# Rescheduling of the input projections, gate-bank seeding and input-buffer hand-over in a three-gate recurrent kernel

A Trainium2 kernel in raw Bass, reviewed for correctness before it was run.

## The reference

~~~python
import numpy as np
import jax
import jax.numpy as jnp
def _softmax(x, axis=-1):
    return jax.nn.softmax(x, axis=axis)
def _gelu(x):
    return jax.nn.gelu(x, approximate=True)
def _silu(x):
    return jax.nn.silu(x)
def _sigmoid(x):
    return jax.nn.sigmoid(x)
def _layernorm(x, axis=-1, eps=1e-05):
    m = jnp.mean(x, axis=axis, keepdims=True)
    v = jnp.var(x, axis=axis, keepdims=True)
    return (x - m) / jnp.sqrt(v + eps)
def _scatter_add(tgt, idx, src, axis=0):
    return tgt.at[idx].add(src)
def _segment_sum(src, seg, n):
    return jax.ops.segment_sum(src, seg, n)
kernel_name = 'mk_cond_resid_d2_seqx_r4_c43050'
def setup_inputs(seed: int=0):
    np.random.seed(seed)
    _w = jnp.asarray
    def _rec_inputs():
        import jax
        import jax.numpy as jnp
        _rk = jax.random.key(seed)
        x = -0.000125 + 0.9999 * jax.random.normal(jax.random.fold_in(_rk, 1), (64, 64, 256), jnp.float32)
        _lenS = 64 - jax.random.randint(jax.random.fold_in(_rk, 7), (64,), 0, max(1, 64 // 4) + 1, jnp.int32)
        _lenS2 = 64 - jax.random.randint(jax.random.fold_in(_rk, 8), (64,), 0, max(1, 64 // 4) + 1, jnp.int32)
        cond_1024 = 0.00782532 + 1.00527 * jax.random.normal(jax.random.fold_in(_rk, 11), (64, 256), jnp.float32)
        return (x, cond_1024)
    x, cond_1024 = _rec_inputs()
    def _L0_cond_setup():
        import jax, jax.numpy as jnp
        import numpy as np
        B, S, D = (8, 1024, 256)
        H = 16
        HD = D // H
        ACT_DIM = 256
        key = jax.random.key(seed)
        ks = jax.random.split(key, 10)
        s = 0.02
        return {'hidden_states': jax.random.normal(ks[0], (B, S, D), jnp.float32), 'activation': jax.random.normal(ks[1], (B, ACT_DIM), jnp.float32), 'W_q': jax.random.normal(ks[2], (D, D), jnp.float32) * s, 'b_q': jnp.zeros((D,), jnp.float32), 'W_kv': jax.random.normal(ks[3], (ACT_DIM, 2 * D), jnp.float32) * s, 'b_kv': jnp.zeros((2 * D,), jnp.float32), 'no_op_k': jax.random.normal(ks[4], (1, H, 1, HD), jnp.float32) * s, 'no_op_v': jax.random.normal(ks[5], (1, H, 1, HD), jnp.float32) * s, 'W_proj': jax.random.normal(ks[6], (D, D), jnp.float32) * s, 'b_proj': jnp.zeros((D,), jnp.float32)}
    _L0_cond_all = _L0_cond_setup()
    _L0_cond_in = {k: v for k, v in _L0_cond_all.items() if k in ('W_q', 'b_q', 'W_kv', 'b_kv', 'no_op_k', 'no_op_v', 'W_proj', 'b_proj')}
    del _L0_cond_all
    def _L1_cond_setup():
        import jax, jax.numpy as jnp
        import numpy as np
        B, T, D_IN, V_IN, E = (64, 128, 256, 256, 256)
        key = jax.random.key(seed)
        ks = jax.random.split(key, 16)
        s = 0.01
        return {'video': jax.random.normal(ks[0], (B, V_IN), jnp.float32), 'seq': jax.random.normal(ks[1], (B, T, D_IN), jnp.float32), 'W_z': jax.random.normal(ks[2], (D_IN, E), jnp.float32) * s, 'U_z': jax.random.normal(ks[3], (E, E), jnp.float32) * s, 'C_z': jax.random.normal(ks[4], (V_IN, E), jnp.float32) * s, 'b_z': jnp.zeros((E,), jnp.float32), 'W_r': jax.random.normal(ks[5], (D_IN, E), jnp.float32) * s, 'U_r': jax.random.normal(ks[6], (E, E), jnp.float32) * s, 'C_r': jax.random.normal(ks[7], (V_IN, E), jnp.float32) * s, 'b_r': jnp.zeros((E,), jnp.float32), 'W': jax.random.normal(ks[8], (D_IN, E), jnp.float32) * s, 'U': jax.random.normal(ks[9], (E, E), jnp.float32) * s, 'C': jax.random.normal(ks[10], (V_IN, E), jnp.float32) * s, 'b': jnp.zeros((E,), jnp.float32)}
    _L1_cond_all = _L1_cond_setup()
    _L1_cond_in = {k: v for k, v in _L1_cond_all.items() if k in ('W_z', 'U_z', 'C_z', 'b_z', 'W_r', 'U_r', 'C_r', 'b_r', 'W', 'U', 'C', 'b')}
    del _L1_cond_all
    return {'x': x, 'cond_1024': cond_1024, 'L0_cond_W_q': _L0_cond_in['W_q'], 'L0_cond_b_q': _L0_cond_in['b_q'], 'L0_cond_W_kv': _L0_cond_in['W_kv'], 'L0_cond_b_kv': _L0_cond_in['b_kv'], 'L0_cond_no_op_k': _L0_cond_in['no_op_k'], 'L0_cond_no_op_v': _L0_cond_in['no_op_v'], 'L0_cond_W_proj': _L0_cond_in['W_proj'], 'L0_cond_b_proj': _L0_cond_in['b_proj'], 'L1_cond_W_z': _L1_cond_in['W_z'], 'L1_cond_U_z': _L1_cond_in['U_z'], 'L1_cond_C_z': _L1_cond_in['C_z'], 'L1_cond_b_z': _L1_cond_in['b_z'], 'L1_cond_W_r': _L1_cond_in['W_r'], 'L1_cond_U_r': _L1_cond_in['U_r'], 'L1_cond_C_r': _L1_cond_in['C_r'], 'L1_cond_b_r': _L1_cond_in['b_r'], 'L1_cond_W': _L1_cond_in['W'], 'L1_cond_U': _L1_cond_in['U'], 'L1_cond_C': _L1_cond_in['C'], 'L1_cond_b': _L1_cond_in['b']}
def reference(x, cond_1024, L0_cond_W_q, L0_cond_b_q, L0_cond_W_kv, L0_cond_b_kv, L0_cond_no_op_k, L0_cond_no_op_v, L0_cond_W_proj, L0_cond_b_proj, L1_cond_W_z, L1_cond_U_z, L1_cond_C_z, L1_cond_b_z, L1_cond_W_r, L1_cond_U_r, L1_cond_C_r, L1_cond_b_r, L1_cond_W, L1_cond_U, L1_cond_C, L1_cond_b):
    import jax
    import jax.numpy as jnp
    def _L0_cond_ref(hidden_states, activation, W_q, b_q, W_kv, b_kv, no_op_k, no_op_v, W_proj, b_proj):
        import jax, jax.numpy as jnp
        import numpy as np
        B, S, D = (8, 1024, 256)
        H = 16
        HD = D // H
        ACT_DIM = 256
        b = hidden_states.shape[0]
        q = hidden_states @ W_q + b_q
        q = q.reshape(b, -1, H, HD).transpose(0, 2, 1, 3)
        kv = activation @ W_kv + b_kv
        k1, v1 = (kv[:, :D], kv[:, D:])
        k1 = k1.reshape(b, 1, H, HD).transpose(0, 2, 1, 3)
        v1 = v1.reshape(b, 1, H, HD).transpose(0, 2, 1, 3)
        k = jnp.concatenate([jnp.broadcast_to(no_op_k, (b, H, 1, HD)), k1], axis=2)
        v = jnp.concatenate([jnp.broadcast_to(no_op_v, (b, H, 1, HD)), v1], axis=2)
        scores = jnp.einsum('bhsd,bhkd->bhsk', q, k)
        w = jax.nn.softmax(scores, axis=-1)
        attn = jnp.einsum('bhsk,bhkd->bhsd', w, v)
        attn = attn.transpose(0, 2, 1, 3).reshape(b, -1, D)
        out = attn @ W_proj + b_proj
        return out
    def _L1_cond_ref(video, seq, W_z, U_z, C_z, b_z, W_r, U_r, C_r, b_r, W, U, C, b):
        import jax, jax.numpy as jnp
        import numpy as np
        B, T, D_IN, V_IN, E = (64, 128, 256, 256, 256)
        vz = video @ C_z + b_z
        vr = video @ C_r + b_r
        vh = video @ C + b
        xz = jnp.einsum('btd,de->bte', seq, W_z)
        xr = jnp.einsum('btd,de->bte', seq, W_r)
        xh = jnp.einsum('btd,de->bte', seq, W)
        def step(h, xs):
            xzt, xrt, xht = xs
            z = jax.nn.sigmoid(xzt + h @ U_z + vz)
            r = jax.nn.sigmoid(xrt + h @ U_r + vr)
            hh = jnp.tanh(xht + r * h @ U + vh)
            h_new = (1.0 - z) * h + z * hh
            return (h_new, h_new)
        h0 = jnp.zeros((seq.shape[0], U.shape[0]), seq.dtype)
        xs = (jnp.swapaxes(xz, 0, 1), jnp.swapaxes(xr, 0, 1), jnp.swapaxes(xh, 0, 1))
        _, out_t = jax.lax.scan(step, h0, xs)
        return jnp.swapaxes(out_t, 0, 1)
    x = x + _L0_cond_ref(x, cond_1024, L0_cond_W_q, L0_cond_b_q, L0_cond_W_kv, L0_cond_b_kv, L0_cond_no_op_k, L0_cond_no_op_v, L0_cond_W_proj, L0_cond_b_proj)
    x = x + _L1_cond_ref(cond_1024, x, L1_cond_W_z, L1_cond_U_z, L1_cond_C_z, L1_cond_b_z, L1_cond_W_r, L1_cond_U_r, L1_cond_C_r, L1_cond_b_r, L1_cond_W, L1_cond_U, L1_cond_C, L1_cond_b)
    return x
_drawn_inputs = setup_inputs
def setup_inputs(seed=0):
    import zlib
    import numpy as np
    out = dict(_drawn_inputs(seed))
    spreads = {'L0_cond_b_q': (0.0, 0.8),
     'L0_cond_b_kv': (0.0, 0.464),
     'L0_cond_b_proj': (0.0, 0.1),
     'L1_cond_b_z': (0.0, 2.0),
     'L1_cond_b_r': (0.0, 2.0),
     'L1_cond_b': (0.0, 0.1)}
    factors = {'L0_cond_W_q': 5.168,
     'L0_cond_no_op_k': 8.0,
     'L0_cond_no_op_v': 8.0,
     'L1_cond_W_z': 7.153,
     'L1_cond_U_z': 44.773,
     'L1_cond_C_z': 8.0,
     'L1_cond_W_r': 24.194,
     'L1_cond_U_r': 64.0,
     'L1_cond_C_r': 8.0,
     'L1_cond_U': 4.192}
    for name, (base, spread) in spreads.items():
        noise = np.random.default_rng([zlib.crc32(name.encode()), seed]).standard_normal(out[name].shape)
        drawn = base * np.exp(spread * noise) if base else spread * noise
        out[name] = jnp.asarray(drawn.astype(out[name].dtype))
    for name, factor in factors.items():
        out[name] = (out[name] * factor).astype(out[name].dtype)
    return out
~~~

## The kernel before

This version passed the check below.

~~~python
from contextlib import ExitStack
import concourse.bass as bass
from concourse import mybir
F32 = mybir.dt.float32
F32R = mybir.dt.float32r
F16 = mybir.dt.float16
I32 = mybir.dt.int32
BF16 = mybir.dt.bfloat16
ALU = mybir.AluOpType
ACT = mybir.ActivationFunctionType
P = 128
HEADS = 16
HALF = 8
GB = 8
TS = 16
GS = 4
BQ, NK, NV, BKV, BP, BZ, BR, BC = 0, 2, 4, 6, 10, 12, 14, 16
VECTORS = 18
H_SCALE = 2.0 ** 10
U_TOP = 2.0 ** 14
Z, R, C = 0, 1, 2
def build(nc, x, condT_vectors, consts, W_qT, W_kv, W_proj, W_z, U_z, C_z, W_r, U_r, C_r, W, U, C_, out):
    B, T, D = x.shape
    KC = D // P
    G = B // GB
    SLICES = T // TS
    PAIRS = TS // 2
    HD = D // HEADS
    assert B == 64 and KC == 2 and HD * HALF == P and GB * HEADS == P and G == 8
    with ExitStack() as ctx:
        def sb(name, shape, dt=F32):
            return ctx.enter_context(nc.sbuf_tensor(name, shape, dt))
        def sem(name):
            return ctx.enter_context(nc.semaphore(name))
        ps = ctx.enter_context(nc.psum_tensor("ps", [P, 8, 512], F32))
        cst = sb("cst", [P, P + HALF + GB])
        ident = cst[:, 0:P]
        head_mask = cst[:, P:P + HALF]
        batch_mask = cst[:, P + HALF:]
        small = sb("small", [P, KC * B + VECTORS])
        condT = small[:, 0:KC * B].rearrange("p (k b) -> p k b", k=KC)
        bias = small[:, KC * B:]
        wqT = sb("wqT", [P, 2, D])
        wkv = sb("wkv", [P, KC, 2 * D])
        wp = sb("wp", [P, KC, D])
        w_in = [sb(f"w_in{g}", [P, KC, D]) for g in range(3)]
        w_rec = [sb(f"w_rec{g}", [P, KC, D]) for g in range(3)]
        w_hi = [sb(f"w_hi{g}", [P, KC, D], F32R) for g in range(3)]
        w_lo = [sb(f"w_lo{g}", [P, KC, D], F32R) for g in range(3)]
        u_part = {g: [sb(f"u{g}_{n}", [P, KC, D], F16 if g == Z else BF16) for n in range(2 if g == Z else 3)]
                  for g in (Z, R, C)}
        w_cond = [sb(f"w_cond{g}", [P, KC, D]) for g in range(3)]
        xn = sb("xn", [P, 2, PAIRS, D])
        kv_off = sb("kv_off", [P, 4])
        dkv = sb("dkv", [P, 4, B])
        blk = sb("blk", [P, 4, B, HALF])
        dq = sb("dq", [P, KC, G, 2, GB * HALF])
        s_off = sb("s_off", [P, G])
        nproj = sb("nproj", [P, G, D])
        x_off = sb("x_off", [P, KC])
        vcond = sb("vcond", [P, 3, KC, B])
        zeros = sb("zeros", [P, 512], BF16)
        xT = sb("xT", [P, KC, T, B])
        x_hi = sb("x_hi", [P, KC, GS * B], F32R)
        x_lo = sb("x_lo", [P, KC, GS * B], F32R)
        w1 = sb("w1", [P, G, TS * GB])
        w1m = sb("w1m", [P, G, TS * GB])
        hs = sb("hs", [P, 2, KC, B])
        h16 = [sb(f"h16_{n}", [P, KC, B], F16) for n in range(2)]
        r_g = sb("r_g", [P, KC, B])
        z_g = sb("z_g", [P, KC, B])
        c_g = sb("c_g", [P, KC, B])
        rh = sb("rh", [P, KC, B])
        rh16 = [sb(f"rh16_{n}", [P, KC, B], F16) for n in range(2)]
        u_max = sb("u_max", [P, 1])
        u_top = sb("u_top", [P, 1])
        u_pow = sb("u_pow", [P, 1])
        u_scale = sb("u_scale", [P, 1])
        scale = sb("scale", [P, 1])
        unscale = sb("unscale", [P, 1])
        keep = sb("keep", [P, KC, B])
        zc = sb("zc", [P, KC, B])
        y = sb("y", [P, 2, KC, 2, B])
        small_in = sem("small_in")
        wkv_in = sem("wkv_in")
        attn_in = sem("attn_in")
        x_in = [sem(f"x_in{s}") for s in range(SLICES)]
        gate_in = [sem("gate_in_z"), sem("gate_in_r"), sem("gate_in_c")]
        uz_in = sem("uz_in")
        cond_w_in = sem("cond_w_in")
        out_done = sem("out_done")
        kv_ready = sem("kv_ready")
        pe_prep = sem("pe_prep")
        act_prep = sem("act_prep")
        dve_prep = sem("dve_prep")
        turn_ready = sem("turn_ready")
        xT_act = sem("xT_act")
        xT_dve = sem("xT_dve")
        score_ready = sem("score_ready")
        w1_ready = sem("w1_ready")
        w1m_ready = sem("w1m_ready")
        attn_ready = sem("attn_ready")
        x1_ready = sem("x1_ready")
        zeros_ready = sem("zeros_ready")
        v_ready = sem("v_ready")
        clean = sem("clean")
        seeded = [sem("seeded_z"), sem("seeded_r"), sem("seeded_c")]
        hs_ready = sem("hs_ready")
        h16_ready = [[sem(f"h16_{n}_ready{k}") for k in range(KC)] for n in range(2)]
        r_pre = [sem(f"r_pre{k}") for k in range(KC)]
        z_pre = [sem(f"z_pre{k}") for k in range(KC)]
        c_pre = [sem(f"c_pre{k}") for k in range(KC)]
        r_ready = [sem(f"r_ready{k}") for k in range(KC)]
        z_ready = sem("z_ready")
        c_ready = [sem(f"c_ready{k}") for k in range(KC)]
        rh_ready = sem("rh_ready")
        rh16_ready = [[sem(f"rh16_{n}_ready{k}") for k in range(KC)] for n in range(2)]
        projected = sem("projected")
        u_max_ready = sem("u_max_ready")
        u_top_ready = sem("u_top_ready")
        scale_ready = sem("scale_ready")
        x_hi_ready = sem("x_hi_ready")
        x_lo_ready = sem("x_lo_ready")
        split = sem("split")
        w_split = sem("w_split")
        zc_ready = [sem(f"zc_ready{k}") for k in range(KC)]
        y_ready = sem("y_ready")
        yT_ready = sem("yT_ready")
        o_ready = sem("o_ready")
        GATE_BANK = {R: 0, Z: 2, C: 4}
        YT_BANK = 6
        GROUPS = T // GS
        assert GROUPS % 2 == 0 and GROUPS >= 4
        def gate(g, m, par, v, n=1):
            at = (par * GS + v) * B
            return ps[:, GATE_BANK[g] + m, at:at + n * B]
        def gate_both(g, par, v, n=1):
            at = (par * GS + v) * B
            return ps[:, GATE_BANK[g]:GATE_BANK[g] + KC, at:at + n * B]
        def x1_of(grp, k):
            return xT[:, k, bass.ds(grp * GS, GS), :].rearrange("p t b -> p (t b)")
        def pair_of(p):
            return xT[:, :, bass.ds(2 * p, 2), :].rearrange("p k t b -> p k (t b)")
        def n_blocks(n):
            for g in range(2):
                for j in range(2):
                    yield (g, j, nproj[j * 64:(j + 1) * 64, 2 * n + g, :],
                           ps[g * 64:(g + 1) * 64, n, j * D:(j + 1) * D])
        def value(eng, v):
            return v if isinstance(v, int) else eng.snap(v)
        def groups(eng, body):
            body(0, 0, first=True)
            with eng.Fori(0, GROUPS // 2 - 1) as i:
                body(2 * i + 1, 1)
                body(2 * i + 2, 0)
            body(GROUPS - 1, 1, last=True)
        block = ctx.enter_context(nc.Block())
        @block.sync
        def _(sp):
            def weights(src, dst, arrived):
                sp.dma_start(dst[:], src.rearrange("(k p) n -> p k n", p=P)).then_inc(arrived, 16)
            def load_x(s):
                for q in range(2):
                    src = x[:, s * TS:(s + 1) * TS, :].rearrange("b (i q) d -> q b i d", q=2)[q]
                    sp.dma_start(xn[q * B:(q + 1) * B, s % 2], src).then_inc(x_in[s], 16)
            sp.dma_start(small[:], condT_vectors).then_inc(small_in, 16)
            sp.dma_start(cst[:], consts).then_inc(small_in, 16)
            weights(W_qT, wqT, attn_in)
            weights(W_proj, wp, attn_in)
            weights(U_z, w_rec[Z], uz_in)
            load_x(0)
            for g, w, u in ((R, W_r, U_r), (C, W, U)):
                weights(w, w_in[g], gate_in[g])
                weights(u, w_rec[g], gate_in[g])
            load_x(1)
            weights(W_z, w_in[Z], gate_in[Z])
            for g, w in ((R, C_r), (Z, C_z), (C, C_)):
                weights(w, w_cond[g], cond_w_in)
            for s in range(2, SLICES):
                sp.wait_ge(turn_ready, 4 * (s - 1))
                load_x(s)
            with sp.Fori(0, T // 2) as pair:
                sp.wait_ge(o_ready, pair + 1)
                for q in range(2):
                    dst = out.rearrange("b (i q) (k e) -> q b i k e", q=2, k=KC)[q][:, bass.ds(pair, 1)]
                    src = pair_of(pair)[q * B:(q + 1) * B]
                    sp.dma_start(dst.rearrange("b i k e -> b (i k) e"), src).then_inc(out_done, 16)
            sp.wait_ge(out_done, 16 * T)
        @block.tensor
        def _(pe):
            mm = nc.tensor.matmul
            pe.wait_ge(small_in, 16 * 2)
            pe.wait_ge(wkv_in, 16)
            for o in range(4):
                for k in range(KC):
                    i = mm(ps[:, o // 2, (o % 2) * B:(o % 2 + 1) * B], wkv[:, k, o * P:(o + 1) * P], condT[:, k, :],
                           start=(k == 0), stop=(k == KC - 1))
                if o % 2:
                    i.then_inc(kv_ready, 1)
            pe.wait_ge(attn_in, 16 * 2)
            pe.wait_ge(dve_prep, 3)
            for k in range(KC):
                for j in range(2):
                    for n in range(2):
                        i = mm(ps[:, 4 + 2 * k + j, n * 256:(n + 1) * 256], wqT[:, j, k * P:(k + 1) * P],
                               blk[:, j, n * B // 2:(n + 1) * B // 2, :], start=True, stop=True)
                    i.then_inc(pe_prep, 1)
            pe.wait_ge(dve_prep, 5)
            for n in range(G // 2):
                for j in range(2):
                    i = mm(ps[:, n, j * D:(j + 1) * D], blk[:, 2 + j, 2 * n * GB:2 * (n + 1) * GB, :],
                           wp[:, j, :], start=True, stop=True)
                i.then_inc(pe_prep, 1)
            def offsets():
                for m in range(KC):
                    for j in range(2):
                        mm(ps[:, 7, m:m + 1], wp[:, j, m * P:(m + 1) * P], bias[:, NV + j:NV + j + 1],
                           start=(j == 0), stop=(j == 1))
                for g in range(G):
                    for j in range(2):
                        i = mm(ps[j * 64:(j + 1) * 64, 7, 8 + g:9 + g], blk[:, j, g * GB:(g + 1) * GB, :],
                               bias[:, BQ + j:BQ + j + 1], start=True, stop=True)
                i.then_inc(pe_prep, 1)
            def v_products():
                pe.wait_ge(cond_w_in, 16 * 3)
                for g in range(3):
                    for m in range(KC):
                        for k in range(KC):
                            i = mm(ps[:, 0, (g * KC + m) * B:(g * KC + m + 1) * B],
                                   w_cond[g][:, k, m * P:(m + 1) * P], condT[:, k, :],
                                   start=(k == 0), stop=(k == KC - 1))
                i.then_inc(pe_prep, 1)
            def turn(s, half):
                pe.wait_ge(x_in[s], 32)
                for q in (2 * half, 2 * half + 1):
                    if q == 0 and s == 0:
                        pe.wait_ge(act_prep, 3)
                    elif q % 2 == 0:
                        pe.wait_ge(xT_act, 2 * s + half)
                    elif 2 * s + half:
                        pe.wait_ge(xT_dve, 2 * s + half)
                    for k in range(KC):
                        for p in range(2):
                            i = nc.tensor.transpose(
                                ps[:, q % 2, k * 256 + p * P:k * 256 + (p + 1) * P],
                                xn[:, s % 2, 2 * q + p, k * P:(k + 1) * P], ident)
                    i.then_inc(turn_ready, 1)
            def set_bits(bank):
                mm(ps[:, bank, :], zeros[:, 0:P], zeros[:], start=True, stop=True).then_inc(clean, 1)
            pe.wait_ge(dve_prep, 6)
            offsets()
            turn(0, 0)
            turn(0, 1)
            pe.wait_ge(dve_prep, 8)
            pe.wait_ge(zeros_ready, 1)
            for s in range(SLICES):
                pe.wait_ge(xT_act, 2 * s + 2)
                pe.wait_ge(xT_dve, 2 * s + 2)
                if s:
                    pe.wait_ge(w1_ready, G * s)
                for g in range(G):
                    for k in range(KC):
                        i = mm(ps[:, 2 + g // 4, (g % 4) * P:(g % 4 + 1) * P], dq[:, k, g],
                               xT[:, k, s * TS:(s + 1) * TS, g * GB:(g + 1) * GB],
                               start=(k == 0), stop=(k == KC - 1))
                    if g % 4 == 3:
                        i.then_inc(score_ready, 1)
                if s == SLICES - 1:
                    v_products()
                    set_bits(1)
                for gh in range(2):
                    if s < SLICES - 1:
                        turn(s + 1, gh)
                    pe.wait_ge(w1m_ready, 2 * s + gh + 1)
                    if gh and s == SLICES - 1:
                        set_bits(2)
                        set_bits(3)
                    for m in range(KC):
                        if gh == 0 and m == 0 and s:
                            pe.wait_ge(x1_ready, 4 * s)
                        bank = ps[:, 4 + gh * 2 + m].rearrange("p (t c) -> p t c", c=4 * GB)
                        for gl in range(4):
                            i = mm(bank[:, :, gl * GB:(gl + 1) * GB],
                                   nproj[:, gh * 4 + gl, m * P:(m + 1) * P], w1m[:, gh * 4 + gl],
                                   start=True, stop=True)
                        i.then_inc(attn_ready, 1)
            pe.wait_ge(v_ready, 1)
            set_bits(0)
            pe.wait_ge(x1_ready, 4 * (SLICES - 1) + 2)
            set_bits(4)
            set_bits(5)
            def add(dst, lhsT, rhs):
                return mm(dst, lhsT, rhs, start=False, stop=False, skip_group_check=True)
            PASSES = [(m, k, n) for ns in ((0, 1), (2,)) for m in range(KC) for k in range(KC) for n in ns]
            def project(g, which, par):
                for m, k, n in PASSES[which]:
                    w, xp = ((w_hi, x_hi), (w_lo, x_hi), (w_hi, x_lo))[n]
                    i = add(gate(g, m, par, 0, GS), w[g][:, k, m * P:(m + 1) * P], xp[:, k])
                if g == C and which.stop == len(PASSES):
                    i.then_inc(projected, 1)
            def recur(g, par, v, n, blocks, parts, ready, one_more, done=None):
                for m in range(KC):
                    for k in blocks:
                        if m == 0:
                            pe.wait_ge(ready[n][k], one_more)
                        for w in range(len(u_part[g]) - n):
                            i = add(gate(g, m, par, v), u_part[g][w][:, k, m * P:(m + 1) * P], parts[n][:, k])
                    if done:
                        i.then_inc(done[m], 1)
            WHILE_RH = [None, slice(0, 1), slice(2, 3), slice(6, 8)]
            WHILE_H = [((R, slice(0, 8)),),
                       ((R, slice(8, 12)), (C, slice(1, 2)), (Z, slice(0, 3))),
                       ((Z, slice(3, 8)), (C, slice(3, 6))),
                       ((Z, slice(8, 12)), (C, slice(8, 12)))]
            def group(grp, par, first=False, last=False):
                for v in range(GS):
                    one_more = value(pe, GS * grp + v + 1)
                    recur(R, par, v, 0, (0,), h16, h16_ready, one_more)
                    if v == 1 and not last:
                        pe.wait_ge(seeded[Z], grp + 2)
                    recur(Z, par, v, 0, (0,), h16, h16_ready, one_more)
                    recur(R, par, v, 0, (1,), h16, h16_ready, one_more)
                    recur(R, par, v, 1, (0, 1), h16, h16_ready, one_more, r_pre)
                    recur(Z, par, v, 0, (1,), h16, h16_ready, one_more)
                    recur(Z, par, v, 1, (0, 1), h16, h16_ready, one_more, z_pre)
                    if not (first and v < 2):
                        pair = 2 * grp + v // 2 - 1
                        if v % 2 == 0:
                            pe.wait_ge(y_ready, 2 * pair + 2)
                            if not first:
                                pe.wait_ge(o_ready, pair)
                        i = nc.tensor.transpose(ps[:, YT_BANK, (v % 2) * P:(v % 2 + 1) * P],
                                                y[:, (v // 2 + 1) % 2, v % 2].rearrange("p t b -> p (t b)"), ident)
                        if v % 2:
                            i.then_inc(yT_ready, 1)
                    if first and v == 0:
                        pe.wait_ge(seeded[C], 2)
                        project(C, slice(0, len(PASSES)), 0)
                    if WHILE_RH[v] and not last:
                        project(C, WHILE_RH[v], 1 - par)
                    recur(C, par, v, 0, (0,), rh16, rh16_ready, one_more)
                    recur(C, par, v, 0, (1,), rh16, rh16_ready, one_more)
                    recur(C, par, v, 1, (0, 1), rh16, rh16_ready, one_more, c_pre)
                    if not last:
                        for g, which in WHILE_H[v]:
                            if v == 0:
                                pe.wait_ge(seeded[g], grp + 2)
                                pe.wait_ge(x_hi_ready, KC * (grp + 2))
                            if v == 1 and g == R:
                                pe.wait_ge(x_lo_ready, KC * (grp + 2))
                            if g == Z:
                                pe.wait_ge(z_ready, one_more)
                            if g == C:
                                pe.wait_ge(c_ready[PASSES[which][-1][0]], one_more)
                            project(g, which, 1 - par)
            pe.wait_ge(x_lo_ready, KC)
            pe.wait_ge(w_split, 6)
            for g in (Z, R):
                pe.wait_ge(seeded[g], 1)
                project(g, slice(0, len(PASSES)), 0)
            groups(pe, group)
            pe.wait_ge(y_ready, T)
            pe.wait_ge(o_ready, T // 2 - 1)
            for k in range(KC):
                i = nc.tensor.transpose(ps[:, YT_BANK, k * P:(k + 1) * P],
                                        y[:, 1, k].rearrange("p t b -> p (t b)"), ident)
            i.then_inc(yT_ready, 1)
        @block.scalar
        def _(act):
            act.dma_start(wkv[:], W_kv.rearrange("(k p) n -> p k n", p=P)).then_inc(wkv_in, 16)
            nc.scalar.preload_act_table(ACT.Sigmoid)
            act.wait_ge(pe_prep, 2)
            nc.scalar.copy(dq[:, 0, :, 0, :], ps[:, 4].rearrange("p (g n) -> p g n", g=G))
            nc.scalar.copy(dq[:, 0, :, 1, :], ps[:, 5].rearrange("p (g n) -> p g n", g=G)).then_inc(act_prep, 1)
            for n in range(2):
                act.wait_ge(pe_prep, 5 + n)
                for g, j, dst, src in n_blocks(n):
                    i = nc.scalar.copy(dst, src)
                i.then_inc(act_prep, 1)
            def turned(s):
                for q in (0, 2):
                    act.wait_ge(turn_ready, 4 * s + q + 1)
                    nc.scalar.copy(
                        xT[:, :, bass.ds(s * TS + 4 * q, 4), :].rearrange("p k t b -> p k (t b)"),
                        ps[:, 0].rearrange("p (k n) -> p k n", k=KC)).then_inc(xT_act, 1)
            def softmax(s, gh):
                for g in range(4 * gh, 4 * gh + 4):
                    if g % 4 == 0:
                        act.wait_ge(score_ready, 2 * s + g // 4 + 1)
                    nc.scalar.activation(w1[:, g], ps[:, 2 + g // 4, (g % 4) * P:(g % 4 + 1) * P],
                                         ACT.Sigmoid, bias=s_off[:, g:g + 1]).then_inc(w1_ready, 1)
            def round_x1(grp, k):
                nc.scalar.copy(x_hi[:, k], x1_of(grp, k)).then_inc(x_hi_ready, 1)
            turned(0)
            act.wait_ge(dve_prep, 9)
            with act.Fori(0, SLICES - 1) as s:
                softmax(s, 0)
                softmax(s, 1)
                turned(s + 1)
            act.wait_ge(x1_ready, 4)
            for k in range(KC):
                round_x1(0, k)
            softmax(SLICES - 1, 0)
            softmax(SLICES - 1, 1)
            def seed(g, par):
                nc.scalar.copy(
                    gate_both(g, par, 0, GS).rearrange("p k (t b) -> p k t b", t=GS),
                    vcond[:, g].rearrange("p k (u b) -> p k u b", u=1).broadcast_to([P, KC, GS, B])
                ).then_inc(seeded[g], 1)
            act.wait_ge(v_ready, 2)
            for g, banks in ((Z, 3), (R, 4), (C, 6)):
                act.wait_ge(clean, banks)
                seed(g, 0)
            seed(C, 1)
            def copy_pair(pair):
                act.wait_ge(yT_ready, pair + 1)
                nc.scalar.copy(pair_of(pair), ps[:, YT_BANK, 0:D].rearrange("p (k e) -> p k e", k=KC)
                               ).then_inc(o_ready, 1)
            def group(grp, par, first=False, last=False):
                for v in range(GS):
                    one_more = value(act, GS * grp + v + 1)
                    if v == 0 and not last:
                        if not first:
                            act.wait_ge(projected, grp + 1)
                            seed(C, 1 - par)
                            round_x1(grp + 1, 0)
                    for m in range(KC):
                        act.wait_ge(r_pre[m], one_more)
                        nc.scalar.activation(r_g[:, m], gate(R, m, par, v), ACT.Sigmoid,
                                             scale=1 / H_SCALE).then_inc(r_ready[m], 1)
                    if v == 0 and not last:
                        seed(R, 1 - par)
                    act.wait_ge(z_pre[KC - 1], one_more)
                    nc.scalar.activation(z_g[:], gate_both(Z, par, v), ACT.Sigmoid,
                                         scale=unscale[:, 0:1]).then_inc(z_ready, 1)
                    if v == 0 and not last:
                        if first:
                            act.wait_ge(projected, 1)
                            round_x1(1, 0)
                        round_x1(grp + 1, 1)
                    for m in range(KC):
                        act.wait_ge(c_pre[m], one_more)
                        nc.scalar.activation(c_g[:, m], gate(C, m, par, v), ACT.Tanh,
                                             scale=1 / H_SCALE).then_inc(c_ready[m], 1)
                    if v == 0 and not last:
                        seed(Z, 1 - par)
                    if v % 2 and not (first and v < 2):
                        copy_pair(2 * grp + v // 2 - 1)
            groups(act, group)
            copy_pair(T // 2 - 1)
        @block.vector
        def _(dve):
            def per_column(v, n):
                return v.rearrange("p (c u) -> p c u", u=1).broadcast_to([P, v.shape[1], n])
            nc.vector.memset(zeros[:], 0.0).then_inc(zeros_ready, 1)
            nc.vector.memset(hs[:, 1], 0.0).then_inc(hs_ready, 1)
            for k in range(KC):
                for n in range(2):
                    nc.vector.memset(h16[n][:, k], 0.0).then_inc(h16_ready[n][k], 1)
            dve.wait_ge(small_in, 16 * 2)
            nc.vector.tensor_tensor(kv_off[:], bias[:, BKV:BKV + 4], bias[:, NK:NK + 4],
                                    ALU.subtract).then_inc(dve_prep, 1)
            dve.wait_ge(dve_prep, 1)
            for n, rows in enumerate((slice(0, 2), slice(2, 4))):
                dve.wait_ge(kv_ready, n + 1)
                nc.vector.tensor_tensor(dkv[:, rows], ps[:, n, 0:2 * B].rearrange("p (o b) -> p o b", o=2),
                                        per_column(kv_off[:, rows], B), ALU.add).then_inc(dve_prep, 1)
                dve.wait_ge(dve_prep, 2 + 2 * n)
                for o in (2 * n, 2 * n + 1):
                    i = nc.vector.tensor_tensor(
                        blk[:, o], per_column(dkv[:, o], HALF),
                        head_mask.rearrange("p (u h) -> p u h", u=1).broadcast_to([P, B, HALF]), ALU.mult)
                i.then_inc(dve_prep, 1)
            dve.wait_ge(uz_in, 16)
            nc.vector.tensor_reduce(u_max[:], w_rec[Z][:].rearrange("p k n -> p (k n)"), mybir.AxisListType.X,
                                    ALU.max, apply_absolute_value=True).then_inc(u_max_ready, 1)
            dve.wait_ge(pe_prep, 4)
            for j in range(2):
                i = nc.vector.tensor_copy(dq[:, 1, :, j, :], ps[:, 6 + j].rearrange("p (g n) -> p g n", g=G))
            i.then_inc(dve_prep, 1)
            dve.wait_ge(u_top_ready, 1)
            nc.vector.tensor_scalar(u_pow[:].bitcast(I32), u_top[:].bitcast(I32), 0x7F800000, None,
                                    ALU.bitwise_and).then_inc(scale_ready, 1)
            dve.wait_ge(scale_ready, 1)
            nc.vector.tensor_scalar(unscale[:], u_pow[:], 2.0 ** -40, 1 / (U_TOP * H_SCALE),
                                    ALU.max, ALU.mult).then_inc(scale_ready, 1)
            dve.wait_ge(scale_ready, 2)
            nc.vector.reciprocal(scale[:], unscale[:]).then_inc(scale_ready, 1)
            dve.wait_ge(scale_ready, 3)
            nc.vector.tensor_scalar(u_scale[:], scale[:], 1 / H_SCALE, None, ALU.mult).then_inc(scale_ready, 1)
            for n in range(2):
                dve.wait_ge(pe_prep, 7 + n)
                for g, j, dst, src in n_blocks(2 + n):
                    i = nc.vector.tensor_copy(dst, src)
                i.then_inc(dve_prep, 1)
            def turned(s, q):
                dve.wait_ge(turn_ready, 4 * s + q + 1)
                nc.vector.tensor_copy(
                    xT[:, :, bass.ds(s * TS + 4 * q, 4), :].rearrange("p k t b -> p k (t b)"),
                    ps[:, 1].rearrange("p (k n) -> p k n", k=KC)).then_inc(xT_dve, 1)
            def mask(s, gh):
                dve.wait_ge(w1_ready, G * s + 4 * gh + 4)
                nc.vector.tensor_tensor(
                    w1m[:, 4 * gh:4 * gh + 4].rearrange("p g (t b) -> p (g t) b", b=GB),
                    w1[:, 4 * gh:4 * gh + 4].rearrange("p g (t b) -> p (g t) b", b=GB),
                    batch_mask.rearrange("p (u b) -> p u b", u=1).broadcast_to([P, 4 * TS, GB]),
                    ALU.mult).then_inc(w1m_ready, 1)
            def block_of(s, gh, m):
                return slice(None), m, bass.ds(s * TS, TS), slice(4 * GB * gh, 4 * GB * (gh + 1))
            def residual(s):
                for gh in range(2):
                    for m in range(KC):
                        dve.wait_ge(attn_ready, 4 * s + 2 * gh + m + 1)
                        cols = xT[block_of(s, gh, m)]
                        nc.vector.scalar_tensor_tensor(
                            out=cols, in0=ps[:, 4 + 2 * gh + m].rearrange("p (t c) -> p t c", t=TS),
                            scalar=x_off[:, m:m + 1], in1=cols,
                            op0=ALU.add, op1=ALU.add).then_inc(x1_ready, 1)
            def rest_of_x1(grp, k):
                dve.wait_ge(x_hi_ready, KC * grp + k + 1)
                nc.vector.tensor_tensor(x_lo[:, k], x1_of(grp, k), x_hi[:, k].bitcast(F32),
                                        ALU.subtract).then_inc(x_lo_ready, 1)
            for q in (1, 3):
                turned(0, q)
            dve.wait_ge(pe_prep, 9)
            nc.vector.tensor_copy(s_off[:], ps[:, 7, 8:8 + G])
            nc.vector.tensor_tensor(x_off[:], ps[:, 7, 0:KC], bias[:, BP:BP + KC],
                                    ALU.add).then_inc(dve_prep, 1)
            dve.wait_ge(dve_prep, 9)
            with dve.Fori(0, SLICES - 1) as s:
                for gh in range(2):
                    mask(s, gh)
                    turned(s + 1, 2 * gh + 1)
                residual(s)
            for gh in range(2):
                mask(SLICES - 1, gh)
            for k in range(KC):
                rest_of_x1(0, k)
            dve.wait_ge(pe_prep, 10)
            nc.vector.tensor_tensor(
                vcond[:].rearrange("p g k b -> p (g k) b"),
                ps[:, 0, 0:6 * B].rearrange("p (o b) -> p o b", o=6),
                per_column(bias[:, BZ:BZ + 6], B), ALU.add).then_inc(v_ready, 1)
            dve.wait_ge(v_ready, 1)
            for g in range(3):
                i = nc.vector.tensor_scalar(vcond[:, g], vcond[:, g],
                                            scale[:, 0:1] if g == Z else H_SCALE, None, ALU.mult)
            i.then_inc(v_ready, 1)
            residual(SLICES - 1)
            def in_parts(whole, a, b, op, whole_ready, parts, parts_ready, count, before=None):
                for k in range(KC):
                    dve.wait_ge(*((zc_ready[k], before) if a is zc else (r_ready[k], count)))
                    if k == KC - 1:
                        nc.vector.tensor_tensor(whole, a[:], b, op).then_inc(whole_ready, 1)
                    nc.vector.tensor_tensor(parts[0][:, k], a[:, k], b[:, k], op).then_inc(parts_ready[0][k], 1)
                for k in range(KC):
                    dve.wait_ge(whole_ready if k == 0 else parts_ready[0][k], count)
                    nc.vector.tensor_tensor(parts[1][:, k], whole[:, k], parts[0][:, k],
                                            ALU.subtract).then_inc(parts_ready[1][k], 1)
            def group(grp, par, first=False, last=False):
                for v in range(GS):
                    t = GS * grp + v
                    one_more, two_more = value(dve, t + 1), value(dve, t + 2)
                    now, prev = hs[:, v % 2], hs[:, (v + 1) % 2]
                    in_parts(rh[:], r_g, prev, ALU.mult, rh_ready, rh16, rh16_ready, one_more)
                    if v == 0 and not last:
                        rest_of_x1(grp + 1, 0)
                    dve.wait_ge(z_ready, one_more)
                    nc.vector.scalar_tensor_tensor(out=keep[:], in0=z_g[:], scalar=1.0, in1=prev,
                                                   op0=ALU.subtract, op1=ALU.mult)
                    for k in range(KC):
                        dve.wait_ge(c_ready[k], one_more)
                        nc.vector.scalar_tensor_tensor(out=zc[:, k], in0=z_g[:, k], scalar=H_SCALE, in1=c_g[:, k],
                                                       op0=ALU.mult, op1=ALU.mult).then_inc(zc_ready[k], 1)
                    in_parts(now, zc, keep[:], ALU.subtract, hs_ready, h16, h16_ready, two_more, one_more)
                    slot = v // 2
                    if v % 2 == 0 and not first:
                        dve.wait_ge(yT_ready, 2 * grp + slot - 1)
                    nc.vector.scalar_tensor_tensor(
                        out=y[:, slot, :, v % 2], in0=now, scalar=1 / H_SCALE,
                        in1=xT[:, :, bass.ds(t, 1), :].rearrange("p k t b -> p k (t b)"),
                        op0=ALU.mult, op1=ALU.add).then_inc(y_ready, 1)
                    if v == 0 and not last:
                        rest_of_x1(grp + 1, 1)
            groups(dve, group)
        @block.gpsimd
        def _(pool):
            tt, copy = nc.gpsimd.tensor_tensor, nc.gpsimd.tensor_copy
            done = [0]
            def after(i):
                i.then_inc(split, 1)
                done[0] += 1
                pool.wait_ge(split, done[0])
            pool.wait_ge(u_max_ready, 1)
            nc.gpsimd.partition_all_reduce(u_top[:], u_max[:], P, bass.bass_isa.ReduceOp.max
                                           ).then_inc(u_top_ready, 1)
            for g in (R, C, Z):
                pool.wait_ge(gate_in[g], 16 if g == Z else 16 * 2)
                if g == Z:
                    pool.wait_ge(scale_ready, 4)
                    nc.gpsimd.tensor_scalar(w_rec[g][:], w_rec[g][:], u_scale[:, 0:1], None, ALU.mult)
                after(nc.gpsimd.tensor_scalar(w_in[g][:], w_in[g][:], scale[:, 0:1] if g == Z else H_SCALE,
                                              None, ALU.mult))
                after(copy(w_hi[g][:], w_in[g][:]))
                tt(w_lo[g][:], w_in[g][:], w_hi[g][:].bitcast(F32), ALU.subtract).then_inc(w_split, 1)
                for part in u_part[g][:-1]:
                    after(copy(part[:], w_rec[g][:]))
                    if part is u_part[Z][0]:
                        tt(u_part[g][-1][:], w_rec[g][:], part[:], ALU.subtract).then_inc(w_split, 1)
                    else:
                        after(tt(w_rec[g][:], w_rec[g][:], part[:], ALU.subtract))
                if g != Z:
                    copy(u_part[g][-1][:], w_rec[g][:]).then_inc(w_split, 1)
_VECTORS = ["L0_cond_b_q", "L0_cond_no_op_k", "L0_cond_no_op_v", "L0_cond_b_kv", "L0_cond_b_proj",
            "L1_cond_b_z", "L1_cond_b_r", "L1_cond_b"]
_MATRICES = ["L0_cond_W_kv", "L0_cond_W_proj", "L1_cond_W_z", "L1_cond_U_z", "L1_cond_C_z",
             "L1_cond_W_r", "L1_cond_U_r", "L1_cond_C_r", "L1_cond_W", "L1_cond_U", "L1_cond_C"]
def kernel(**inputs):
    import numpy as np
    import concourse.bacc as bacc
    from concourse.bass_utils import run_bass_kernel_spmd
    nc = bacc.Bacc("TRN2", target_bir_lowering=False, num_devices=1)
    arrays, args = {}, []
    def give(name, a):
        a = np.ascontiguousarray(a)
        arrays[name] = a
        args.append(nc.dram_tensor(name, a.shape, mybir.dt.from_np(a.dtype), kind="ExternalInput").ap())
    x, cond = np.asarray(inputs["x"]), np.asarray(inputs["cond_1024"])
    give("in_x", x)
    blocks = [cond[:, k * P:(k + 1) * P].T for k in range(cond.shape[1] // P)]
    blocks += [np.asarray(inputs[name]).reshape(-1, P).T for name in _VECTORS]
    give("in_cond_vectors", np.concatenate(blocks, axis=1))
    p = np.arange(P)
    give("in_consts", np.concatenate([np.eye(P), p[:, None] // 16 == np.arange(HALF),
                                      p[:, None] // HALF % GB == np.arange(GB)], axis=1).astype(np.float32))
    give("in_W_qT", np.asarray(inputs["L0_cond_W_q"]).T)
    for name in _MATRICES:
        give("in_" + name, np.asarray(inputs[name]))
    args.append(nc.dram_tensor("out_0", x.shape, F32, kind="ExternalOutput").ap())
    build(nc, *args)
    r = run_bass_kernel_spmd(nc, [arrays], core_ids=[0])
    return r.results[0]["out_0"]
~~~

## The change

The change spreads the next group's projection matmuls differently over the four time steps of a group, so that PE fills its waiting time more evenly. It seeds the R and C gate banks two groups ahead, at the last step of the group that has just finished with that half of the bank. R and C therefore start with both halves seeded, and ScalarE no longer seeds them at the critical first step. One semaphore, `x_used`, replaces `projected` and tells ScalarE when all projections from `x_hi` and `x_lo` are done, so both halves of the next rounding can be issued together.

~~~diff
--- before.py
+++ after.py
@@ -114,9 +114,9 @@
         z_ready = sem("z_ready")
         c_ready = [sem(f"c_ready{k}") for k in range(KC)]
         rh_ready = sem("rh_ready")
         rh16_ready = [[sem(f"rh16_{n}_ready{k}") for k in range(KC)] for n in range(2)]
-        projected = sem("projected")
+        x_used = sem("x_used")
         u_max_ready = sem("u_max_ready")
         u_top_ready = sem("u_top_ready")
         scale_ready = sem("scale_ready")
         x_hi_ready = sem("x_hi_ready")
@@ -295,10 +295,9 @@
             def project(g, which, par):
                 for m, k, n in PASSES[which]:
                     w, xp = ((w_hi, x_hi), (w_lo, x_hi), (w_hi, x_lo))[n]
                     i = add(gate(g, m, par, 0, GS), w[g][:, k, m * P:(m + 1) * P], xp[:, k])
-                if g == C and which.stop == len(PASSES):
-                    i.then_inc(projected, 1)
+                return i
             def recur(g, par, v, n, blocks, parts, ready, one_more, done=None):
                 for m in range(KC):
                     for k in blocks:
                         if m == 0:
@@ -306,13 +305,13 @@
                         for w in range(len(u_part[g]) - n):
                             i = add(gate(g, m, par, v), u_part[g][w][:, k, m * P:(m + 1) * P], parts[n][:, k])
                     if done:
                         i.then_inc(done[m], 1)
-            WHILE_RH = [None, slice(0, 1), slice(2, 3), slice(6, 8)]
+            WHILE_RH = [None, slice(0, 1), slice(5, 6), slice(10, 12)]
             WHILE_H = [((R, slice(0, 8)),),
-                       ((R, slice(8, 12)), (C, slice(1, 2)), (Z, slice(0, 3))),
-                       ((Z, slice(3, 8)), (C, slice(3, 6))),
-                       ((Z, slice(8, 12)), (C, slice(8, 12)))]
+                       ((R, slice(8, 12)), (C, slice(1, 5))),
+                       ((Z, slice(0, 4)), (C, slice(6, 10))),
+                       ((Z, slice(4, 12)),)]
             def group(grp, par, first=False, last=False):
                 for v in range(GS):
                     one_more = value(pe, GS * grp + v + 1)
                     recur(R, par, v, 0, (0,), h16, h16_ready, one_more)
@@ -334,9 +333,9 @@
                         if v % 2:
                             i.then_inc(yT_ready, 1)
                     if first and v == 0:
                         pe.wait_ge(seeded[C], 2)
-                        project(C, slice(0, len(PASSES)), 0)
+                        project(C, slice(0, len(PASSES)), 0).then_inc(x_used, 1)
                     if WHILE_RH[v] and not last:
                         project(C, WHILE_RH[v], 1 - par)
                     recur(C, par, v, 0, (0,), rh16, rh16_ready, one_more)
                     recur(C, par, v, 0, (1,), rh16, rh16_ready, one_more)
@@ -351,9 +350,11 @@
                             if g == Z:
                                 pe.wait_ge(z_ready, one_more)
                             if g == C:
                                 pe.wait_ge(c_ready[PASSES[which][-1][0]], one_more)
-                            project(g, which, 1 - par)
+                            i = project(g, which, 1 - par)
+                        if v == GS - 1:
+                            i.then_inc(x_used, 1)
             pe.wait_ge(x_lo_ready, KC)
             pe.wait_ge(w_split, 6)
             for g in (Z, R):
                 pe.wait_ge(seeded[g], 1)
@@ -410,41 +411,42 @@
             act.wait_ge(v_ready, 2)
             for g, banks in ((Z, 3), (R, 4), (C, 6)):
                 act.wait_ge(clean, banks)
                 seed(g, 0)
-            seed(C, 1)
+                if g != Z:
+                    seed(g, 1)
             def copy_pair(pair):
                 act.wait_ge(yT_ready, pair + 1)
                 nc.scalar.copy(pair_of(pair), ps[:, YT_BANK, 0:D].rearrange("p (k e) -> p k e", k=KC)
                                ).then_inc(o_ready, 1)
             def group(grp, par, first=False, last=False):
                 for v in range(GS):
                     one_more = value(act, GS * grp + v + 1)
-                    if v == 0 and not last:
-                        if not first:
-                            act.wait_ge(projected, grp + 1)
-                            seed(C, 1 - par)
-                            round_x1(grp + 1, 0)
+                    if v == 0 and not (first or last):
+                        act.wait_ge(x_used, grp + 1)
+                        for k in range(KC):
+                            round_x1(grp + 1, k)
                     for m in range(KC):
                         act.wait_ge(r_pre[m], one_more)
                         nc.scalar.activation(r_g[:, m], gate(R, m, par, v), ACT.Sigmoid,
                                              scale=1 / H_SCALE).then_inc(r_ready[m], 1)
-                    if v == 0 and not last:
-                        seed(R, 1 - par)
+                    if v == GS - 1 and not last:
+                        seed(R, par)
                     act.wait_ge(z_pre[KC - 1], one_more)
                     nc.scalar.activation(z_g[:], gate_both(Z, par, v), ACT.Sigmoid,
                                          scale=unscale[:, 0:1]).then_inc(z_ready, 1)
-                    if v == 0 and not last:
-                        if first:
-                            act.wait_ge(projected, 1)
-                            round_x1(1, 0)
-                        round_x1(grp + 1, 1)
+                    if first and v == 0:
+                        act.wait_ge(x_used, 1)
+                        for k in range(KC):
+                            round_x1(1, k)
                     for m in range(KC):
                         act.wait_ge(c_pre[m], one_more)
                         nc.scalar.activation(c_g[:, m], gate(C, m, par, v), ACT.Tanh,
                                              scale=1 / H_SCALE).then_inc(c_ready[m], 1)
                     if v == 0 and not last:
                         seed(Z, 1 - par)
+                    if v == GS - 1 and not last:
+                        seed(C, par)
                     if v % 2 and not (first and v < 2):
                         copy_pair(2 * grp + v // 2 - 1)
             groups(act, group)
             copy_pair(T // 2 - 1)
~~~

## The check

The check is the build for the chip, then a run in the instruction-level simulator with its race detector on. The run must end, and the outputs must be finite and agree with the reference within bounds. The ways it can end:

A. it passes
B. a data race: two accesses to the same memory (SBUF, PSUM or DRAM) that nothing orders, a PSUM bank conflict among them
C. a semaphore race: a wait that different increments can meet, or an increment or clear that is not ordered with a wait and can change what the wait sees
D. deadlock or hang: instructions wait on each other for ever, whether the build finds the cycle, the simulator stops, or the run times out
E. NaN or inf turns up in an output or on the way
F. wrong values: finite, but they differ from the reference by more than the check allows
G. a read of memory that was never written or still holds another tile's data, or an access out of bounds
H. the build refuses the kernel: no space, an operand or instruction that the hardware rules do not allow, or a check of the builder such as low-precision accumulation
I. the chip stops the program with an error

## The review, before the run

**Projection coverage.** `PASSES` has twelve entries: 0–3 have m=0, 4–7 have m=1, 8–9 have m=0, 10–11 have m=1.
- C now runs as 0, 1–4, 5, 6–9 and 10–11. Z runs as 0–3 and 4–11. R is unchanged.
- Each entry runs once, so the sums are complete.

**`x_used`.** The first full C projection gives 1, and each non-last group adds 1 on its last Z matmul at `v == GS - 1`.
- Before group grp rounds, the count is grp+1, which matches `act.wait_ge(x_used, grp + 1)`.
- All reads of `x_hi` and `x_lo` for that round precede the increment in PE order.
- `rest_of_x1` waits on `x_hi_ready`, so the rewrite of `x_lo` is covered too.
- No wait cycle: the increment needs `z_ready` of the previous group, which ScalarE has already issued.

**Seed counts in the loop.** R and C start at 2 and gain 1 per group. `pe.wait_ge(seeded[g], grp + 2)` for R is therefore met by the seed from group grp-1. Z starts at 1 and still gains 1 at `v == 0`. Both are correct.

**Loop seeds against PE writes.**
- `seed(R, par)` at v=3 follows both R activations. PE next writes banks 0–1 after `h16_ready`, which comes from `c_ready`, later in ScalarE order. Safe.
- `seed(C, par)` follows both tanh instructions. PE next writes banks 4–5 in `recur(C, ...)` of the next group, behind `rh16_ready` and so behind later R activations. Safe.

**Bank sharing.** Both parities of a gate share one 2 KiB bank: 2·4·64 fp32 = 512. Writing one parity while ScalarE touches the other is therefore a same-bank access on all partitions. The Trainium skill's page "PSUM — Partial Sum Buffer" says such accesses from two engines collide even at disjoint columns, so ordering must be by bank. The old waits on `z_ready`, `c_ready` and `seeded[Z]` did this.

**Doubtful place 1: C at v=2.** The guard is `pe.wait_ge(c_ready[PASSES[which][-1][0]], one_more)`, which looks only at the last entry.
- For `slice(6, 10)` the last entry is 9, with m=0, so PE waits on `c_ready[0]`.
- Entries 6 and 7 come first and have m=1, so they write bank 5.
- ScalarE issues the m=1 tanh, which reads bank 5, after the m=0 tanh. `c_ready[0]` says nothing about it.
- The preceding `z_ready` wait is earlier still. PE learns of the m=1 tanh only through the next step's `h16_ready`.
- The old slices with both halves, (3,6) and (8,12), ended in m=1, so their wait covered both. The new (1,5) also ends in m=1 and is fine.
- The four Z matmuls in front may delay PE past the tanh, but that is timing and not an order.

**Doubtful place 2: the first R projection.** ScalarE now issues `seed(R, 0)` and then `seed(R, 1)`, both on banks 0–1. PE still does `pe.wait_ge(seeded[g], 1)` before projecting R into parity 0.
- One increment covers only the first seed. `x_lo_ready` and `w_split` do not depend on the second.
- For C the matching wait is `pe.wait_ge(seeded[C], 2)`; R did not get the same treatment.

**Other checks.**
- The `clean` thresholds 3, 4 and 6 still match the `set_bits` order.
- Z banks are guarded by `seeded[Z]` at v=1 and by `z_ready`.
- Seeded values, scales, dtypes, shapes and the accumulate bits are unchanged. The spare seed in the group before the last is never used.
- The conflicting columns are disjoint, so ordinary arithmetic would still agree. What is missing is order between engines on a bank.

The guard in front of C `slice(6, 10)` deserves the least trust, with the first R projection close behind.

Chances: A 10%, B 82%, C 2%, D 2%, E 0.5%, F 1%, G 0.5%, H 1%, I 1%.

Forecast: B

## The result

The version failed with a data race.

~~~text
PsumBankConflict: PSUM bank conflict (core 0): PE WRITE(ps) and the earlier Activation WRITE(ps) both use PSUM bank 0, partitions 0-31, and nothing orders them: the earlier instruction is Activation instruction #56 and engine PE is only synchronized with Activation instructions through #55. Two engines may not access one 2048-byte PSUM bank within the same 32-partition quadrant at the same time, reads included and whether or not their bytes overlap (here partitions 0-127 on Activation and 0-127 on PE): the bank is one single-ported RAM per partition and the hardware does not arbitrate. On trn2 the NEFF runs to completion and NRT reports TRAINIUM_NC_ERROR_TYPE_PSUM_COLLISION (NRT_EXEC_COMPLETED_WITH_ERR, code 1004), a colliding read can return corrupted data and a colliding Activation or DVE write is mostly dropped; measured for every pairing of a PE write, an Activation read or write and a DVE read or write in one block, clean across quadrants and across banks. Order the two with a semaphore wait, or put them on different banks. (neuron-cc's scheduler fences such pairs, in a pass concourse does not run; Tile serializes the accesses to each PSUM bank.)
Prior Instruction I-1806 : ACT TensorCopy out=[dt.float32@ps_set+256:[[4096, 128], [512, 2], [1, 256]]] in=[dt.float32@vcond_set+128:[[384, 128], [64, 2], [0, 4], [1, 64]]]  update:S[seeded_r]++1
Current Instruction I-438 :  PE Matmult wait:S[seeded_r]>=1 out=[dt.float32@ps_set:[[4096, 128], [1, 256]]] in=[dt.float32r@x_hi_set:[[512, 128], [1, 256]], dt.float32r@w_hi1_set:[[512, 128], [1, 128]]] start_tensor_calc=False stop_tensor_calc=False tile_size=(128, 128) tile_position=(0, 0) 
~~~

## The repair

A later version passed the same check. Against the failing version:

~~~diff
--- before.py
+++ after.py
@@ -314,6 +314,8 @@
             def group(grp, par, first=False, last=False):
                 for v in range(GS):
                     one_more = value(pe, GS * grp + v + 1)
+                    if v == 0:
+                        pe.wait_ge(seeded[R], grp + 2)
                     recur(R, par, v, 0, (0,), h16, h16_ready, one_more)
                     if v == 1 and not last:
                         pe.wait_ge(seeded[Z], grp + 2)
@@ -332,8 +334,9 @@
                                                 y[:, (v // 2 + 1) % 2, v % 2].rearrange("p t b -> p (t b)"), ident)
                         if v % 2:
                             i.then_inc(yT_ready, 1)
+                    if v == 0:
+                        pe.wait_ge(seeded[C], grp + 2)
                     if first and v == 0:
-                        pe.wait_ge(seeded[C], 2)
                         project(C, slice(0, len(PASSES)), 0).then_inc(x_used, 1)
                     if WHILE_RH[v] and not last:
                         project(C, WHILE_RH[v], 1 - par)
@@ -343,21 +346,20 @@
                     if not last:
                         for g, which in WHILE_H[v]:
                             if v == 0:
-                                pe.wait_ge(seeded[g], grp + 2)
                                 pe.wait_ge(x_hi_ready, KC * (grp + 2))
                             if v == 1 and g == R:
                                 pe.wait_ge(x_lo_ready, KC * (grp + 2))
                             if g == Z:
                                 pe.wait_ge(z_ready, one_more)
                             if g == C:
-                                pe.wait_ge(c_ready[PASSES[which][-1][0]], one_more)
+                                pe.wait_ge(c_ready[max(m for m, k, n in PASSES[which])], one_more)
                             i = project(g, which, 1 - par)
                         if v == GS - 1:
                             i.then_inc(x_used, 1)
             pe.wait_ge(x_lo_ready, KC)
             pe.wait_ge(w_split, 6)
             for g in (Z, R):
-                pe.wait_ge(seeded[g], 1)
+                pe.wait_ge(seeded[g], 1 if g == Z else 2)
                 project(g, slice(0, len(PASSES)), 0)
             groups(pe, group)
             pe.wait_ge(y_ready, T)
@@ -429,11 +431,12 @@
                         act.wait_ge(r_pre[m], one_more)
                         nc.scalar.activation(r_g[:, m], gate(R, m, par, v), ACT.Sigmoid,
                                              scale=1 / H_SCALE).then_inc(r_ready[m], 1)
-                    if v == GS - 1 and not last:
-                        seed(R, par)
                     act.wait_ge(z_pre[KC - 1], one_more)
                     nc.scalar.activation(z_g[:], gate_both(Z, par, v), ACT.Sigmoid,
                                          scale=unscale[:, 0:1]).then_inc(z_ready, 1)
+                    if v == GS - 1 and not last:
+                        act.wait_ge(r_ready[KC - 1], one_more)
+                        seed(R, par)
                     if first and v == 0:
                         act.wait_ge(x_used, 1)
                         for k in range(KC):
@@ -445,6 +448,7 @@
                     if v == 0 and not last:
                         seed(Z, 1 - par)
                     if v == GS - 1 and not last:
+                        act.wait_ge(c_ready[KC - 1], one_more)
                         seed(C, par)
                     if v % 2 and not (first and v < 2):
                         copy_pair(2 * grp + v // 2 - 1)
~~~

## Which parts matter

Each of these was run through the same check:

- the repair without its part at lines 317 to 317 (from `recur(R, par, v, 0, (0,), h16, h16_ready, one_more)`) of the failing version: passed the check
- the repair without its part at lines 335 to 336 (from `if first and v == 0:`) of the failing version: passed the check
- only the part of the repair at lines 360 to 360 (from `pe.wait_ge(seeded[g], 1)`) of the failing version: failed with a data race ("PsumBankConflict: PSUM bank conflict (core 0): PE WRITE(ps) and the earlier Activation READ(ps) both use PSUM bank 5, partitions 0-31, and nothing orders them: the earlier instruction is Activation instruction #76 and engine PE is only synchronized with Activation instructions through #75. Two engines may not access one 2048-byte PSUM bank within the same 32-partition quadrant at the same time, reads included and whether or not their bytes overlap (here partitions 0-127 on Activation and 0-127 on PE): the bank is one single-ported RAM per partition and t")
- the repair without its part at lines 346 to 353 (from `pe.wait_ge(seeded[g], grp + 2)`) of the failing version: failed with a data race ("PsumBankConflict: PSUM bank conflict (core 0): PE WRITE(ps) and the earlier Activation READ(ps) both use PSUM bank 5, partitions 0-31, and nothing orders them: the earlier instruction is Activation instruction #76 and engine PE is only synchronized with Activation instructions through #75. Two engines may not access one 2048-byte PSUM bank within the same 32-partition quadrant at the same time, reads included and whether or not their bytes overlap (here partitions 0-127 on Activation and 0-127 on PE): the bank is one single-ported RAM per partition and t")
- the repair without its part at lines 432 to 433 (from `if v == GS - 1 and not last:`) of the failing version: failed with a data race ("RaceCondition: Single-core race (core 0) / WRITE(ps) without proper synchronization with prior op READ(ps) which is Activation instruction #77, but this WRITE is only synchronized with Activation instructions through #76. / Prior Instruction I-1849 : ACT Activation wait:S[r_pre0]>=4 out=[dt.float32@r_g_set:[[128, 128], [1, 64]]] in=[dt.float32@ps_set+192:[[4096, 128], [1, 64]], 0, 0.0009765625, 0] func=ActivationFunctionType.Sigmoid  update:S[r_ready0]++1")
- the repair without its part at lines 437 to 448 (from `if first and v == 0:`) of the failing version: failed with a data race ("RaceCondition: Single-core race (core 0) / WRITE(ps) without proper synchronization with prior op READ(ps) which is Activation instruction #80, but this WRITE is only synchronized with Activation instructions through #78. / Prior Instruction I-1855 : ACT Activation wait:S[c_pre0]>=4 out=[dt.float32@c_g_set:[[128, 128], [1, 64]]] in=[dt.float32@ps_set+2240:[[4096, 128], [1, 64]], 0, 0.0009765625, 0] func=ActivationFunctionType.Tanh  update:S[c_ready0]++1")

## Why

**The printed conflict.** In the changed ScalarE prologue, the loop runs `seed(g, 0)` and then, under `if g != Z:`, `seed(g, 1)`. ScalarE's order is therefore Z parity 0, R parity 0, R parity 1, C parity 0, C parity 1.

The R seed of parity 1 is the prior instruction in the message. It writes `ps_set+256` with `[512, 2], [1, 256]`, which is columns 256–511 of banks 0 and 1, from `vcond_set+128`, the R row.

On PE, the code before `groups(pe, group)` still runs `pe.wait_ge(seeded[g], 1)` for R. The first R seed, Activation #55, meets that wait. PE then issues `project(R, ...)` into bank 0, columns 0–255, while #56 may still be writing the other half of the same bank. The columns are disjoint but the bank is one. Before the change only one R seed existed at that point, so a wait for 1 covered every seed.

**Three more faults behind it.** The run with only the line 360 part gets past this message and fails on bank 5. Counting from #56:
- The two C seeds are #57 and #58.
- Group 0, v=0 takes #59–#66 and v=1 takes #67–#71.
- At v=2, R takes #72 and #73, Z #74, and the two tanh instructions #75 and #76.

So #76 is the m=1 tanh at v=2. The guard in front of that slice waits only for `c_ready[0]`, because `PASSES[9]` has m=0, while entries 6 and 7 of `slice(6, 10)` write bank 5.

The other two are on ScalarE alone. `seed(R, par)` at v=3 overwrites columns 0–255 of the R banks straight after that step's sigmoids read columns 192–255. `seed(C, par)` does the same after the tanh instructions. The partial runs report #77 (`ps_set+192`, waiting `S[r_pre0]>=4`) and #80 (`ps_set+2240`, bank 4). ScalarE's own knowledge of its completions ends at #76 and #78 there. Formerly the R seed wrote the half opposite to the one just read. The C seed wrote the half that the group before had read, but behind `act.wait_ge(projected, grp + 1)`, whose increment PE gave only after waiting for `c_ready[1]` of that group's last step.

**What the repair does.**
- Line 360, `1 if g == Z else 2`, waits for both R seeds. It removes the printed message. Z keeps 1 because it has one seed by then.
- Lines 346–353 replace the last entry's m by `max(m for m, k, n in PASSES[which])`, so both tanh reads are covered. Leaving this part out brings back the bank 5 conflict. The same part drops `pe.wait_ge(seeded[g], grp + 2)`. Dropping a wait cannot order anything, so by the code the `max` is the cure.
- Lines 432–433 take the unguarded R seed away. Lines 437–448 put it after the Z sigmoid behind `act.wait_ge(r_ready[KC - 1], one_more)`, and put `act.wait_ge(c_ready[KC - 1], one_more)` before the C seed. Leaving out either part fails.

These are real waits on the last of the instructions that must finish, so they cure the missing order and do not merely silence the check.

**What has nothing to do with it.** The repair passes without the wait for `seeded[R]` at line 317, and separately without the part at 335–336. By the code, PE's `h16_ready` and `rh16_ready` waits already reach back past the seeds made at `v == GS - 1` through DVE and later ScalarE instructions, and the prologue seeds are covered by line 360 for R and by the wait for two `seeded[C]` increments for C.

**Not settled.** Dropping lines 317 and 335–336 together was not run. Keeping the R seed in its old place with a wait on `r_ready` in front was not run, so whether the move past the Z sigmoid is needed is open. The full repair without line 360 was not run; the failing version and the line 360 run carry that point.

## On a chip

The two conflicts between PE and ScalarE can do harm on trn2: the Trainium skill's page "PSUM — Partial Sum Buffer" and the tool message say that such an overlap ends with status 1004, mostly drops the colliding ScalarE write and can corrupt a colliding read, so an R seed could be lost or a tanh input spoiled. Whether the instructions really overlap in time is not shown. For ScalarE's own write after read nothing shown says what the chip does.

## The review in hindsight

The forecast was right, and "Doubtful place 2" decided it: it set the two increments from `seed(R, 0)` and `seed(R, 1)` against `pe.wait_ge(seeded[g], 1)`, and that is the pair in the message. "Doubtful place 1" is also confirmed, by the bank 5 message at #76.

The order of the two doubts did not match the order of the messages. The review put C `slice(6, 10)` first, but the R projection stands before `groups(pe, group)` in PE's program and so comes up earlier.

The larger flaw is in the two lines ending "Safe." under "Loop seeds against PE writes". Both asked only when PE next writes the bank. Neither compared the seed's columns with what ScalarE itself had just read. `gate(R, m, par, v)` at v=3 covers columns `par*256 + 192` onwards, `seed(R, par)` covers all 256 columns of that parity, and no wait stands between them. For R the old code seeded `1 - par`, at `v == 0`, so changing the argument to `par` was the sign. For C the half is the same one as before, since `1 - par` was counted from the next group; the sign was that the `projected` wait in front of the seed had gone. The runs without lines 432–433 and without lines 437–448 show both as races.

## What to carry to other kernels

When a change adds an increment to a semaphore, revisit every wait on that semaphore, including those in the prologue outside the loop; a threshold that once meant "all" may now mean "the first". When a list of work is cut into new slices, a guard taken from the last entry must be recomputed from every bank that the slice writes. When a refill moves next to the last read of the same columns, check the issuing engine against its own earlier reads as well as against other engines. For two engines in PSUM compare banks and quadrants, since disjoint columns of one bank and quadrant do not help.
